# A change to a kernel

A Trainium2 kernel in raw Bass. Each change is traced through the code before it is run; then its result is given, and at the end why.

## The inputs

The reference program's inputs, by name, type and shape:

~~~text
L0_attn_inputs_embeds: float32 [8, 256, 128]
L0_attn_Wqkv: float32 [12, 384, 128]
L0_attn_bqkv: float32 [12, 384]
L0_attn_Wproj: float32 [12, 128, 128]
L0_attn_bproj: float32 [12, 128]
L0_ffn_q_w: float32 [128, 128]
L0_ffn_k_w: float32 [128, 128]
L0_ffn_v_w: float32 [128, 128]
L0_ffn_out_w: float32 [128, 128]
L0_ffn_gate_w: float32 [128, 128]
L0_ffn_gate_b: float32 [128]
L0_ffn_scale_w: float32 [16, 8]
L0_ffn_n1_g: float32 [128]
L0_ffn_n1_b: float32 [128]
L0_ffn_n2_g: float32 [128]
L0_ffn_n2_b: float32 [128]
L0_ffn_moe_gate_w: float32 [128, 8]
L0_ffn_moe_gate_b: float32 [8]
L0_ffn_w1: float32 [8, 128, 256]
L0_ffn_b1: float32 [8, 256]
L0_ffn_ln_g: float32 [8, 256]
L0_ffn_ln_b: float32 [8, 256]
L0_ffn_w2: float32 [8, 256, 128]
L0_ffn_b2: float32 [8, 128]
L0_ffn_res_scale: float32 [8]
~~~

## The kernel

This version passes the check below. Parts that the changes do not touch are left out, as marked.

~~~python
import numpy as np
import concourse.bass as bass
from concourse import mybir
from concourse.alu_op_type import AluOpType as ALU
from contextlib import ExitStack
fp32 = mybir.dt.float32
bf16 = mybir.dt.bfloat16
u32 = mybir.dt.uint32
ACT = mybir.ActivationFunctionType
AX = mybir.AxisListType
P = 128
B, T, C = 8, 256, 128
TT = T // P
NT = B * TT
L = 12
H = 16
HD = C // H
E, F = 8, 256
FC = F // P
GB = 4
Q4 = 4
QW = P // Q4
EPS = 1e-5
SCALE = float(np.float32(1.0) / np.sqrt(np.float32(HD)))
NS = (NT * P + (E - 1) * (P - 1)) // P
NX = NS + 2
NSLOT = 3
CBQ, CBP, CKT, CVT, CQT, CPT, CQN = 0, 1, 2, 2 + C, 2 + 2 * C, 2 + 3 * C, 2 + 4 * C
CQB = CQN + C
WCOLS = CQB
BQ = C + B
def build(nc, x_d, lw_d, lb_d, fw, consts, out_d):
    ctx = ExitStack()
    with ctx:
        def sb(name, shape, dt=fp32):
            return ctx.enter_context(nc.sbuf_tensor(name, shape, dt))
        def sem(name):
            return ctx.enter_context(nc.semaphore(name))
        X = sb("X", [P, B, TT, C])
        XT = sb("XT", [P, B, T])
        IR = sb("IR", [P, B, C])
        BR = sb("BR", [B, 2, 2 * C])
        KV = sb("KV", [P, 2 * C])
        MEAN = sb("MEAN", [P, B])
        MEAN0 = sb("MEAN0", [P, B])
        MSUM = sb("MSUM", [P, B])
        IDN = sb("IDN", [P, P])
        MASK = sb("MASK", [P, Q4, QW])
        DIAG = sb("DIAG", [B, B])
        AVG = sb("AVG", [P, P])
        arena = sb("ARENA", [P, 10752])
        at = [0]
        def piece(n, *dims):
            v = arena[:, at[0]:at[0] + n]
            at[0] += n
            names = "abcd"[:len(dims)]
            return v.rearrange(f"p ({' '.join(names)}) -> p {' '.join(names)}", **dict(zip(names, dims)))
        G = piece(B * C, B, C)
        RT = piece(B * C, B, C)
        IA = piece(2 * B * C, 2, B, C)
        U = piece(B * C, B, C)
        GV = piece(B * C, B, C)
        MF = piece(B * C, B, C)
        BT = piece(B * BQ, B, BQ)
        V8 = piece(B * C, B, C)
        WL = piece(2 * (WCOLS + B), 2, WCOLS + B)
        at[0] = 0
        HT = piece(NT * P, NT, P)
        QF = piece(NT * P, NT, P)
        QP = piece(3 * NT * P // 2, 3 * NT * P // 2).bitcast(bf16).rearrange("p (s t) -> p s t", s=3)
        KP = piece(3 * NT * P // 2, 3 * NT * P // 2).bitcast(bf16).rearrange("p (s t) -> p s t", s=3)
        KF = HT
        ON = HT
        OTS = sb("OTS", [P, 3, Q4, T])
        VT = sb("VT", [P, NT + TT, H, HD])
        VS = sb("VS", [P, NSLOT, TT, H, QW])
        PT = sb("PT", [P, 4, 2, T])
        STK = sb("STK", [P, 2, NSLOT, H, T], bf16)
        QS, KS = STK[:, 0], STK[:, 1]
        TH = sb("TH", [P, NT, P])
        X2 = sb("X2", [P, NT, C])
        NM = sb("NM", [P, NSLOT, H, TT])
        SHF = sb("SHF", [TT * H // 2, 2, P])
        SH = sb("SH", [TT * H // 2, 2, 3, P], bf16)
        RC = sb("RC", [P, 2, H])
        QW_ = {n: sb(n, [P, C]) for n in ("qw", "kw", "vw", "ow", "gw")}
        SWB = sb("SWB", [P, P])
        SWC = sb("SWC", [P, 1])
        GBH = sb("GBH", [P, 2])
        EM = sb("EM", [P, P])
        ROWS = sb("ROWS", [P, 4, C])
        MG = sb("MG", [P, E])
        ER = sb("ER", [P, 3, E])
        NH = sb("NH", [P, NT])
        ST = sb("ST", [P, NT, 6])
        MV = sb("MV", [P, NT, 2])
        VE = sb("VE", [P, NT])
        RS = sb("RS", [P, NT])
        OT = QF
        late = STK[:].rearrange("p a b c d -> p (a b c d)").bitcast(fp32)
        la = [0]
        def late_piece(n):
            la[0] += n
            return late[:, la[0] - n:la[0]]
        X2T = late_piece(NT * P)
        ACC = late_piece(NT * C).rearrange("p (n c) -> p n c", n=NT)
        XS = late_piece(4 * C).rearrange("p (u k c) -> p u k c", u=2, k=2)
        YS = late_piece(4 * C).rearrange("p (u k c) -> p u k c", u=2, k=2)
        XST = late_piece(4 * P).rearrange("p (u t) -> p u t", u=2)
        HN = late_piece(4 * F).rearrange("p (u k f) -> p u k f", u=2, k=2)
        GT = late_piece(4 * F).rearrange("p (u c t) -> p u c t", u=2, c=FC)
        W1 = sb("W1", [P, E, F])
        W2 = sb("W2", [P, E, FC, C])
        LNW = sb("LNW", [P, 2, FC, E])
        B1F = TH[0:3].rearrange("p n c -> p (n c)")
        B2F = X2[0:3, 0:E].rearrange("p n c -> p (n c)")
        B1P = sb("B1P", [P, E * F], bf16)
        B2P = sb("B2P", [P, E * C], bf16)
        ONE3 = sb("ONE3", [P, P], bf16)
        ALF = sb("ALF", [3, 2])
# ... lines 121 to 124 left out
        NB = sb("NB", [P, NT])
        vals = VT[:].rearrange("p n h d -> p (n h d)")
        va = [0]
        def value_piece(n, a, b):
            va[0] += n
            return vals[:, va[0] - n:va[0]].rearrange("p (a b) -> p a b", a=a)
        RT8 = [value_piece(NT * E, NT, E) for n in range(3)]
        OH = value_piece((NT + 1) * E, NT + 1, E)
        SUMS = [value_piece((NT // 2 + NT) * E, NT // 2 + NT, E) for _ in range(2)]
        BASE = value_piece(NT * E, NT, E)
        UNIT = value_piece(P * 2, 2, P)
        SC_ = value_piece(E * NT + E * E + NX, 1, E * NT + E * E + NX)[:, 0]
        FULL = value_piece(E * NT, E, NT)
        BEFORE = value_piece(E * E, E, E)
        LATER = value_piece(NX * (E - 2), NX, E - 2)
        TILES = SC_[:, 0:E * NT].rearrange("p (e k) -> p e k", e=E)
        LOWER = SC_[:, E * NT:E * NT + E * E].rearrange("p (e d) -> p e d", e=E)
        TILE = SC_[:, E * NT + E * E:]
        NTILE, START = sb("NTILE", [P, E]), sb("START", [P, E])
        SLOT, TEXP = sb("SLOT", [P, NT]), sb("TEXP", [P, NX])
        SLOTI = sb("SLOTI", [P, NT], u32)
        TEXPI = sb("TEXPI", [P, NX], u32)
        R1 = [sb(f"R1_{n}", [P, NT]) for n in range(6)]
        RSC = sb("RSC", [P, NT])
        WS = sb("WS", [P, NT])
        SW = sb("SW", [P, NT])
        PS = ctx.enter_context(nc.psum_tensor("PS", [P, 8, 512], fp32))
        scr = nc.dram_tensor("parts", (2, H, 3, HD, (NT + TT) * P), bf16).ap()
        xs_d = nc.dram_tensor("sorted_x2", (NS * P, C), fp32).ap()
        ys_d = nc.dram_tensor("sorted_outputs", (NS * P, C), fp32).ap()
        scm = nc.dram_tensor("shifts", (NSLOT, 3, H, T), bf16).ap()
        def bank(g, k):
            return PS[:, 4 * g + k, :]
        def batches(ap):
            return ap.rearrange("p (b c) -> p b c", b=GB)
        s_const = sem("const_loaded")
        s_x = sem("x_loaded")
        s_w = [sem(f"layer_weights_loaded_{u}") for u in range(2)]
        s_zero = sem("pool_constants_set")
        s_mrow = sem("mean_rows_summed")
        s_mcol = sem("mean_columns_summed")
        s_xc = sem("x_centred")
# ... lines 167 to 170 left out
        s_mean = sem("mean_ready")
# ... lines 172 to 217 left out
        s_scr = [sem(f"parts_stored_{u}") for u in range(2)]
        s_stk = [sem(f"stack_loaded_{u}") for u in range(NSLOT)]
        s_mxd = sem("max_scores_done")
        s_max = sem("maxima_taken")
# ... lines 222 to 228 left out
        s_qk = sem("scores_done")
# ... lines 230 to 234 left out
        s_rc = sem("sums_inverted")
        s_on = sem("outputs_normalised")
        s_we = sem("expert_weights_loaded")
        s_eb = sem("expert_bias_parts_ready")
        s_ebp = sem("b2_parts_ready")
        s_gbh = sem("half_gate_bias_ready")
        s_ott = sem("normalised_outputs_transposed")
        s_otc = sem("transposed_outputs_copied")
# ... lines 243 to 286 left out
        NPAIR = NS // 2
        assert NS % 2 == 0 and NPAIR % 2 == 1
        FINAL = [("expert", 0), ("expert", 1), ("block", 0), ("expert", 2), ("block", 1), ("expert", 3), ("block", 2), ("block", 3)]
        def tile_experts(engine, first, n):
            return nc.values_load_multi_w_load_instructions(
                TEXPI[0:1, bass.ds(first, n)], engines=(engine,), min_val=0, max_val=E - 2,
                skip_runtime_bounds_check_because="it counts E - 2 comparisons")[1]
        def alone(engine, semaphore, value):
            engine.wait_ge(semaphore, value)
            engine.nop(nofuse=True)
        XN = X[:].rearrange("p b t c -> p (b t) c")
        cols = lambda i: slice(4 * P * i, 4 * P * (i + 1))
        flat = lambda ap: ap.rearrange("p a c -> p (a c)")
        XTF = XT[:].rearrange("p b t -> p (b t)")
        SROW = 3 * QW
        KEXP, KMAX = SROW + 3, 2 * QW + HD
        @block.sync
        def _(sp):
            sp.dma_start(AVG[:], consts["avg"]).then_inc(s_const, 16)
            for i in range(4):
                sp.dma_start(X[:, 2 * i:2 * i + 2], x_d[2 * i:2 * i + 2].rearrange("b (p t) c -> p b t c", t=TT)).then_inc(s_x, 16)
            sp.dma_start(IDN[:], consts["ident"]).then_inc(s_const, 16)
            sp.dma_start(MASK[:], consts["mask"]).then_inc(s_const, 16)
            sp.dma_start(DIAG[:], consts["diag"]).then_inc(s_const, 16)
            sp.dma_start(B1F, fw["b1"].broadcast_to([3, E * F])).then_inc(s_eb, 16)
            sp.dma_start(ALF[:], consts["alf"]).then_inc(s_eb, 16)
            sp.dma_start(B2F, fw["b2"].broadcast_to([3, E * C])).then_inc(s_ebp, 16)
            for u in range(2):
                sp.dma_start(WL[:, u, 0:WCOLS], lw_d[u]).then_inc(s_w[u], 16)
                sp.dma_start(BR[:, u, :], lb_d[u:u + 1, :].broadcast_to([B, 2 * C])).then_inc(s_w[u], 16)
            sp.wait_ge(s_vsz, 1)
            sp.dma_start(xs_d.rearrange("(p n) c -> p (n c)", p=P), VS[:].rearrange("p a b c d -> p (a b c d)")[:, 0:NS * C]).then_inc(s_zf, 16)
# ... lines 319 to 321 left out
            with sp.Fori(0, L // 2 - 1) as i:
                for u in range(2):
                    sp.wait_ge(s_mean, 2 * i + u + 2)
                    sp.dma_start(WL[:, u, 0:WCOLS], lw_d[bass.ds(2 * i + u + 2, 1)].rearrange("l p c -> p (l c)")).then_inc(s_w[u], 16)
                    sp.dma_start(BR[:, u, :], lb_d[bass.ds(2 * i + u + 2, 1), :].broadcast_to([B, 2 * C])).then_inc(s_w[u], 16)
            for n, w in QW_.items():
                sp.dma_start(w[:], fw[n]).then_inc(s_wf, 16)
            sp.dma_start(SWC[:], fw["swc"]).then_inc(s_wf, 16)
            sp.dma_start(EM[:], consts["em"]).then_inc(s_wf, 16)
            sp.dma_start(GBH[:, 0:1], fw["gb"]).then_inc(s_we, 16)
            sp.dma_start(ROWS[:], fw["rows"].broadcast_to([P, 4 * C]).rearrange("p (r c) -> p r c", r=4)).then_inc(s_we, 16)
            sp.dma_start(ER[:], fw["er"].broadcast_to([P, 3 * E]).rearrange("p (r c) -> p r c", r=3)).then_inc(s_we, 16)
            sp.dma_start(MG[:], fw["mg"]).then_inc(s_we, 16)
            sp.dma_start(W1[:], fw["w1"]).then_inc(s_we, 16)
            sp.dma_start(W2[:], fw["w2"]).then_inc(s_we, 16)
            sp.dma_start(LNW[:], fw["lnw"]).then_inc(s_we, 16)
            def store_parts(half):
                sp.wait_ge(s_q3, 2 * half + 2)
                sp.wait_ge(s_k3, 2 * half + 2)
                t = slice(half * B // 2 * T, (half + 1) * B // 2 * T)
                for n, part in enumerate((QP, KP)):
                    for r in range(3):
                        sp.dma_start(scr[n, :, r, :, t], part[:, r, t]).then_inc(s_scr[half], 16)
            def load_stack(n, slot):
                tok = bass.ds(n * T, T)
                q = scr[0, :, :, :, tok].rearrange("h s d t -> s d h t")
                k = scr[1, :, :, :, tok].rearrange("h s d t -> (s d) h t")
                row = 0
                for part, times in ((0, 3), (1, 2), (2, 1)):
                    for _ in range(times):
                        sp.dma_start(QS[HD * row:HD * (row + 1), slot], q[part]).then_inc(s_stk[slot], 16)
                        row += 1
                row = 0
                for parts in (3, 2, 1):
                    sp.dma_start(KS[HD * row:HD * (row + parts), slot], k[0:HD * parts]).then_inc(s_stk[slot], 16)
                    row += parts
            def load_shift(n, slot, half):
                heads = slice(half * H // 2, (half + 1) * H // 2)
                sp.wait_ge(s_shd, 2 * n + half + 1)
                sp.dma_start(scm[slot, :, heads, :].rearrange("s h (q t) -> (h q) s t", q=TT), SH[:, half]).then_inc(s_shs[half], 16)
                sp.wait_ge(s_shs[half], 16 * (n + 1))
                sp.dma_start(QS[SROW:SROW + 3, slot, heads, :], scm[slot, :, heads, :]).then_inc(s_shl[half], 16)
            store_parts(0)
            sp.wait_ge(s_stk0, 5)
            sp.wait_ge(s_scr[0], 16 * 6)
            load_stack(0, 0)
            store_parts(1)
            for n in range(1, NSLOT):
                load_stack(n, n)
            sp.wait_ge(s_scr[1], 16 * 6)
            for half in range(2):
                load_shift(0, 0, half)
            def sp_step(i, c, last):
                b = NSLOT * i + c
                if not last and c > 0:
                    sp.wait_ge(s_qk, 16 * b)
                    load_stack(b + 2, (c + 2) % NSLOT)
                if not last:
                    for half in range(2):
                        load_shift(b + 1, (c + 1) % NSLOT, half)
            sp_step(0, 0, False)
            with sp.Fori(0, 2) as i:
                for u in range(3):
                    sp_step(i, 1 + u, False)
            sp.wait_ge(s_vs, NSLOT + 6)
            sp.dma_start(UNIT, consts["unit"].rearrange("p (a b) -> p a b", a=2)).then_inc(s_sc, 16)
            sp.dma_start(SC_, consts["slots"].broadcast_to([P, E * NT + E * E + NX])).then_inc(s_sc, 16)
            sp.wait_ge(s_sct, 16 * NT)
            def load_sorted(m, u):
                if not isinstance(m, int) or m > 1:
                    sp.wait_ge(s_xst, m + 1 - 2)
                sp.dma_start(XS[:, u], xs_d[bass.ds(2 * m * P, 2 * P)].rearrange("(k p) c -> p k c", k=2)).then_inc(s_xs[u], 16)
            def store_outputs(m, u):
                sp.wait_ge(s_yc, m + 1)
                sp.dma_start(ys_d[bass.ds(2 * m * P, 2 * P)].rearrange("(k p) c -> p k c", k=2), YS[:, u]).then_inc(s_ys[u], 16)
            for m in range(5):
                load_sorted(m, m % 2)
# ... lines 399 to 404 left out
            for i in range(4):
                sp.wait_ge(s_fo, i + 1)
                sp.dma_start(out_d[2 * i:2 * i + 2].rearrange("b (p t) c -> p b t c", t=TT),
                             ACC[:, 4 * i:4 * i + 4].rearrange("p (b t) c -> p b t c", t=TT)).then_inc(s_out, 16)
            sp.wait_ge(s_out, 64)
        @block.gpsimd
        def _(pool):
            nc.gpsimd.memset(B2P[:], 0.0).then_inc(s_ebp, 1)
            nc.gpsimd.memset(VS[:], 0.0).then_inc(s_vsz, 1)
            nc.gpsimd.memset(KV[:], 0.0).then_inc(s_zero, 1)
            nc.gpsimd.memset(V8[:], 0.0).then_inc(s_zero, 1)
            pool.wait_ge(s_const, 64)
            nc.gpsimd.tensor_copy(RT[:], IDN[:].unsqueeze(1).broadcast_to([P, B, C])).then_inc(s_zero, 1)
            nc.gpsimd.tensor_copy(IA[:, 1], IDN[:].unsqueeze(1).broadcast_to([P, B, C])).then_inc(s_zero, 1)
            nc.gpsimd.memset(NH[:], -0.5).then_inc(s_stk0, 1)
            nc.gpsimd.memset(VT[:, NT:], 0.0).then_inc(s_stk0, 1)
            nc.gpsimd.memset(STK[:].bitcast(u32), 0).then_inc(s_stk0, 1)
            pool.wait_ge(s_zf, 48)
            nc.gpsimd.memset(VS[:, :, :, :, HD:HD + 1], 1.0).then_inc(s_stk0, 1)
            pool.wait_ge(s_stk0, 4)
            nc.gpsimd.memset(KS[SROW:SROW + 3], 1.0).then_inc(s_stk0, 1)
            pool.wait_ge(s_stk0, 5)
            def rstd(i):
                t = slice(4 * i, 4 * i + 4)
                pool.wait_ge(s_mv, i + 1)
                nc.gpsimd.tensor_scalar(VE[:, t], MV[:, t, 1], EPS, None, ALU.add).then_inc(s_ve, 1)
                pool.wait_ge(s_ve, i + 1)
                nc.gpsimd.tensor_tensor(RS[:, t], VE[:, t], NH[:, t], ALU.pow).then_inc(s_rs, 1)
            for i in range(4):
                rstd(i)
            for half in range(2):
                for i in (2 * half, 2 * half + 1):
                    k, c = flat(KF)[:, cols(i)], cols(i)
                    pool.wait_ge(s_k1, i + 1)
                    nc.gpsimd.tensor_tensor(k, k, KP[:, 0, c], ALU.subtract).then_inc(s_k1r, 1)
                for i in (2 * half, 2 * half + 1):
# ... lines 441 to 443 left out
            def batch_values(b, slot):
                nc.gpsimd.tensor_copy(VS[:, slot, :, :, 0:HD], VT[:, bass.ds(b * TT, TT)]).then_inc(s_vs, 1)
            def shift_parts(n, half, first=False):
                m = 2 * n + half
                pool.wait_ge(s_shb, m + 1)
                if not first:
                    alone(pool, s_shs[half], 16 * n)
                else:
                    pool.wait_ge(s_vs, NSLOT)
                nc.gpsimd.tensor_copy(SH[:, half, 1], SHF[:, half]).then_inc(s_shc, 1)
                pool.wait_ge(s_shc, m + 1)
                nc.gpsimd.tensor_tensor(SH[:, half, 2], SHF[:, half], SH[:, half, 1], ALU.subtract).then_inc(s_shd, 1)
# ... lines 456 to 460 left out
            def pool_step(i, c):
                b = NSLOT * i + c
                if c > 0:
                    pool.wait_ge(s_pv, 8 * b)
                    alone(pool, s_shd, 2 * b + 2)
                    batch_values(b + 2, (c + 2) % NSLOT)
                    pool.wait_ge(s_vs, b + 3)
                for half in range(2):
                    shift_parts(b + 1, half)
# ... lines 470 to 484 left out
            def hidden_rstd(m, u):
                alone(pool, s_mv2, m + 1)
                nc.gpsimd.tensor_scalar(VE2[:, u], MV2[:, u, :, 1], EPS, None, ALU.add).then_inc(s_ve2, 1)
                alone(pool, s_ve2, m + 1)
                nc.gpsimd.tensor_tensor(RS2[:, u], VE2[:, u], NH[:, 0:2], ALU.pow).then_inc(s_rs2, 1)
# ... lines 490 to 493 left out
            def gather(i):
                for n in range(4 * i, 4 * i + 4):
                    nc.gpsimd.indirect_dma_start(ACC[:, n, :], None, ys_d, bass.IndirectOffsetOnAxis(SLOTI[:, n:n + 1], 0)).then_inc(s_got[i], 16)
            def late_rstd(k):
                part, i = FINAL[k]
                t = slice(4 * i, 4 * i + 4)
                pool.wait_ge(s_mv, 8 + k + 1)
                nc.gpsimd.tensor_scalar(VE[:, t], MV[:, t, 1], EPS, None, ALU.add).then_inc(s_ve, 1)
                pool.wait_ge(s_ve, 8 + k + 1)
                nc.gpsimd.tensor_tensor(RS[:, t], VE[:, t], NH[:, t], ALU.pow).then_inc(s_rs, 1)
                if part == "block":
                    pool.wait_ge(s_rs, 8 + k + 1)
                    nc.gpsimd.tensor_tensor(VE[:, t], MV[:, t, 0], RS[:, t], ALU.mult).then_inc(s_nb, 1)
                    pool.wait_ge(s_nb, 2 * i + 1)
                    nc.gpsimd.tensor_scalar(NB[:, t], VE[:, t], -1.0, None, ALU.mult).then_inc(s_nb, 1)
            for u in range(2):
                pool.wait_ge(s_ys[u], 16 + 16 * ((NPAIR + 1 - u) // 2))
            gather(0)
            gather(1)
# ... lines 513 to 519 left out
        def _(pe):
            mm = nc.tensor.matmul
            pe.wait_ge(s_const, 64)
            pe.wait_ge(s_x, 64)
            for g in range(2):
                for t in range(TT):
                    last = mm(batches(bank(g, 0)), AVG[:], X[:, GB * g:GB * (g + 1), t, :], start=t == 0, stop=t == TT - 1)
                last.then_inc(s_mrow, 1)
            for b in range(B):
                for t in range(TT):
                    last = mm(bank(0, 1)[:, b:b + 1], X[:, b, t, :], AVG[:, 0:1], start=t == 0, stop=t == TT - 1)
            last.then_inc(s_mcol, 1)
            pe.wait_ge(s_xc, 4)
            for g in range(2):
                for b in range(GB):
                    xb = X[:, GB * g + b]
                    for t in range(TT):
                        last = mm(bank(g, 2)[:, b * C:(b + 1) * C], xb[:, t, :], xb[:, t, :], start=t == 0, stop=t == TT - 1)
# ... lines 538 to 542 left out
            pe.wait_ge(s_xt, 4)
            pe.wait_ge(s_zero, 5)
            def rt_product(l, u, g):
                if g == 0:
                    pe.wait_ge(s_kv, l + 1)
                else:
                    pe.wait_ge(s_qb, l + 1)
                pe.wait_ge(s_rt, 2 * l + g + 1)
                for n in range(GB * g, GB * (g + 1)):
                    last = mm(bank(g, 3)[:, (n % GB) * C:(n % GB + 1) * C], IA[:, 1 - u, n, :], RT[:, n, :], start=True, stop=True)
                last.then_inc(s_r, 1)
            with pe.Fori(0, L // 2) as i:
                for u in range(2):
                    l = 2 * i + u
                    W = WL[:, u]
# ... lines 558 to 641 left out
            def max_scores(M, j, slot, loaded):
                pe.wait_ge(s_stk[slot], 144 * loaded)
                if M is not None:
                    pe.wait_ge(s_max, M - 1)
                for k in range(4):
                    h = 4 * (j // 2) + k
                    last = mm(PS[:, 2 * (j % 2) + k // 2, (k % 2) * T:(k % 2 + 1) * T],
                              QS[0:KMAX, slot, h, (j % 2) * P:(j % 2 + 1) * P], KS[0:KMAX, slot, h, :], start=True, stop=True)
                last.then_inc(s_mxd, 1)
            def shift_rows(n, half, slot):
                pe.wait_ge(s_max, 8 * n + 4 * half + 4)
                nm = NM[:, slot, half * H // 2:(half + 1) * H // 2, :].rearrange("p h q -> p (h q)")
                nc.tensor.transpose(PS[0:H, 7, 0:P], nm, IDN[:]).then_inc(s_mt, 1)
            def pv(b, j, slot, first):
                if j == 0:
                    pe.wait_ge(s_vs, b + 1)
                pe.wait_ge(s_exp, 16 * b + 2 * j + 2)
                if j % 2 == 0 and not (first and j == 0):
                    pe.wait_ge(s_ot, 4 * b + j // 2)
                for k in range(4):
                    last = mm(PS[QW * k:QW * (k + 1), 6, 0:T], VS[:, slot, j % 2, 4 * (j // 2) + k, :],
                              PT[:, (2 * j + k // 2) % 4, k % 2, :], start=j % 2 == 0, stop=j % 2 == 1)
                last.then_inc(s_pv, 1)
            def out_tokens(b, qt, slot):
                pe.wait_ge(s_ot, 4 * b + 4)
                for g in range(Q4):
                    last = nc.tensor.transpose(PS[:, 7, g * P:(g + 1) * P], OTS[:, slot, g, qt * P:(qt + 1) * P], IDN[:])
                last.then_inc(s_tr, 1)
# ... lines 670 to 673 left out
                    shift_rows(0, 0, 0)
            pe.wait_ge(s_shb, 1)
            shift_rows(0, 1, 0)
            for j in range(3):
                max_scores(8 + j, j, 1, 1)
            def pe_step(i, c, first=False, last=False):
                b, r = NSLOT * i + c, c % NSLOT
                for j in range(8):
                    if not last:
                        a = c + (1 if j < 5 else 2)
                        max_scores(8 * b + j + 11, (j + 3) % 8, a % NSLOT, i + a // NSLOT + 1)
                    if j % 4 == 0:
                        pe.wait_ge(s_shl[j // 4], 16 * b + 16)
                    for k in (0, 1):
                        if not (first and j == 0):
                            pe.wait_ge(s_exp, 16 * b + 2 * j + k - 1)
                        for hh in (0, 1):
                            h = 4 * (j // 2) + 2 * k + hh
                            o = mm(PS[:, 4 + k, hh * T:(hh + 1) * T], KS[0:KEXP, r, h, (j % 2) * P:(j % 2 + 1) * P],
                                   QS[0:KEXP, r, h, :], start=True, stop=True)
                        o.then_inc(s_qk, 1)
                    if j > 0:
                        pv(b, j - 1, r, first)
                    elif not first:
                        pv(b - 1, 7, (c - 1) % NSLOT, False)
                    if j == 2 and not last:
                        pe.wait_ge(s_shb, 2 * b + 2)
                        shift_rows(b + 1, 0, (c + 1) % NSLOT)
                    if j == 3 and not first:
                        pe.wait_ge(s_shb, 16 if last else 2 * b + 3)
                        out_tokens(b - 1, 0, (c - 1) % NSLOT)
                    if j == 5 and not first:
                        pe.wait_ge(s_on, 2 * b - 1)
                        out_tokens(b - 1, 1, (c - 1) % NSLOT)
                    if j == 6 and not last:
                        if first:
                            pe.wait_ge(s_shb, 3)
                        else:
                            pe.wait_ge(s_on, 2 * b)
                        shift_rows(b + 1, 1, (c + 1) % NSLOT)
# ... lines 714 to 720 left out
                pe.wait_ge(s_on, 14 + qt)
                out_tokens(7, qt, 7 % NSLOT)
            pe.wait_ge(s_on, 16)
            pe.wait_ge(s_max, 67)
            for i in range(4):
                for k in range(4):
                    last = nc.tensor.transpose(PS[:, i, k * P:(k + 1) * P], ON[:, 4 * i + k, :], IDN[:])
# ... lines 728 to 754 left out
            def turn_x(h, u):
                pe.wait_ge(s_xs[u], 16 * h + 16)
                for k in range(2):
                    last = nc.tensor.transpose(PS[:, 4 + u, k * P:(k + 1) * P], XS[:, u, k], IDN[:])
                last.then_inc(s_xst, 1)
            def hidden(m, u, x):
                pe.wait_ge(s_xsc, m + 1)
                for k in range(2):
                    out = PS[:, u, k * F:(k + 1) * F]
                    mm(out, ONE3[:], B1P[:, bass.ds(x[k] * F, F)], start=True, stop=False)
                    last = mm(out, XST[:, u, k * P:(k + 1) * P], W1[:, bass.ds(x[k], 1), :].rearrange("p o f -> p (o f)"),
                              start=False, stop=True)
                last.then_inc(s_h1, 1)
            def turn_hidden(m, u):
                pe.wait_ge(s_nrm, m + 1)
                for c in range(FC):
                    for k in range(2):
                        last = nc.tensor.transpose(PS[:, 2 + u, (2 * c + k) * P:(2 * c + k + 1) * P], HN[:, u, k, c * P:(c + 1) * P], IDN[:])
                last.then_inc(s_td, 1)
            def output(m, u, x):
                pe.wait_ge(s_gl, m + 1)
                for k in range(2):
                    out = PS[:, 6 + u, k * C:(k + 1) * C]
                    mm(out, ONE3[:], B2P[:, bass.ds(x[k] * C, C)], start=True, stop=False)
                    for c in range(FC):
                        last = mm(out, GT[:, u, c, k * P:(k + 1) * P], W2[:, bass.ds(x[k], 1), c, :].rearrange("p o c -> p (o c)"),
                                  start=False, stop=c == FC - 1)
                last.then_inc(s_y, 1)
            pe.wait_ge(s_eb, 40)
            pe.wait_ge(s_ebp, 22)
            pe.wait_ge(s_te, 1)
            x = tile_experts(mybir.EngineType.PE, 0, 4)
            turn_x(0, 0)
# ... lines 788 to 861 left out
            def copy_out(b, g, slot):
                act.wait_ge(s_pv, 8 * b + 2 * g + 2)
                copy(OTS[:, slot, g, :], PS[:, 6, 0:T]).then_inc(s_ot, 1)
# ... lines 865 to 895 left out
            def gelu(m, u, x):
                alone(act, s_td, m + 1)
                for k in range(2):
                    for c in range(FC):
                        o = nc.scalar.activation(GT[:, u, c, k * P:(k + 1) * P], PS[:, 2 + u, (2 * c + k) * P:(2 * c + k + 1) * P], ACT.Gelu,
                                                 scale=LNW[:, 0, c, bass.ds(x[k], 1)], bias=LNW[:, 1, c, bass.ds(x[k], 1)])
                o.then_inc(s_gl, 1)
            def copy_output(h, u, m):
                act.wait_ge(s_ys[u], 16 * h + 16)
                act.wait_ge(s_y, m + 1)
                copy(YS[:, u].rearrange("p k c -> p (k c)"), PS[:, 6 + u, 0:2 * C]).then_inc(s_yc, 1)
# ... lines 907 to 923 left out
        @block.vector
        def _(dve):
            tt = nc.vector.tensor_tensor
            nc.vector.memset(ONE3[:], 0.0).then_inc(s_eb, 1)
            nc.vector.memset(B1P[:].bitcast(u32), 0).then_inc(s_eb, 1)
            dve.wait_ge(s_eb, 34)
            nc.vector.memset(ONE3[0:3, :], 1.0).then_inc(s_eb, 1)
            dve.wait_ge(s_ebp, 17)
            for full, parts, done, k in ((B1F, B1P, s_eb, 35), (B2F, B2P, s_ebp, 17)):
                nc.vector.tensor_copy(parts[0:3], full).then_inc(done, 1)
                dve.wait_ge(done, k + 1)
                nc.vector.scalar_tensor_tensor(full, parts[0:3], ALF[:, 0:1], full, ALU.mult, ALU.add).then_inc(done, 1)
                dve.wait_ge(done, k + 2)
                nc.vector.tensor_copy(parts[0:3], full).then_inc(done, 1)
                dve.wait_ge(done, k + 3)
                nc.vector.scalar_tensor_tensor(full, parts[0:3], ALF[:, 1:2], full, ALU.mult, ALU.add).then_inc(done, 1)
                dve.wait_ge(done, k + 4)
                nc.vector.tensor_copy(parts[0:3], full).then_inc(done, 1)
            for g in range(2):
                dve.wait_ge(s_mrow, g + 1)
                for t in range(TT):
                    xg = X[:, GB * g:GB * (g + 1), t, :]
                    if g == 0 and t == 0:
                        dve.wait_ge(s_mcol, 1)
                    tt(xg, xg, batches(bank(g, 0)), ALU.subtract).then_inc(s_xc, 1)
            nc.vector.tensor_copy(MEAN[:], bank(0, 1)[:, 0:B]).then_inc(s_mean, 1)
            nc.vector.tensor_copy(MEAN0[:], bank(0, 1)[:, 0:B]).then_inc(s_zero, 1)
            for g in range(2):
                dve.wait_ge(s_gram, g + 1)
                nc.vector.tensor_copy(G[:, GB * g:GB * (g + 1), :], batches(bank(g, 2))).then_inc(s_g, 1)
            dve.wait_ge(s_zero, 5)
            with dve.Fori(0, L // 2) as i:
                for u in range(2):
# ... lines 957 to 959 left out
                    dve.wait_ge(s_qbd, l + 1)
                    nc.vector.tensor_scalar(WL[:, u, CQB:CQB + B], bank(1, 3)[:, 0:B], WL[:, u, CBQ:CBQ + 1], None, ALU.add).then_inc(s_qb, 1)
                    dve.wait_ge(s_kv, l + 1)
                    for g in range(2):
                        tt(V8[0:B, GB * g:GB * (g + 1)], KV[0:B, C:].unsqueeze(1).broadcast_to([B, GB, C]),
                           DIAG[:, GB * g:GB * (g + 1)].unsqueeze(2).broadcast_to([B, GB, C]), ALU.mult).then_inc(s_v8, 1)
                    for g in range(2):
                        dve.wait_ge(s_k, 2 * l + g + 1)
# ... lines 968 to 997 left out
            def statistics(src, i, k0):
                for k in range(4):
                    o = nc.vector.bn_stats(ST[:, 4 * i + k, :], src(k))
                o.then_inc(s_st, 1)
                dve.wait_ge(s_st, k0 + i + 1)
                for k in range(4):
                    o = nc.vector.bn_aggr(MV[:, 4 * i + k, :], ST[:, 4 * i + k, :])
                o.then_inc(s_mv, 1)
# ... lines 1006 to 1034 left out
            def take_max(M, j, slot):
                dve.wait_ge(s_mxd, M + 1)
                g = 4 * (j // 2)
                nc.vector.tensor_reduce(NM[:, slot, g:g + 4, j % 2],
                                        PS[:, 2 * (j % 2):2 * (j % 2) + 2, :].rearrange("p k (h t) -> p (k h) t", h=2),
                                        AX.X, ALU.max, negate=True).then_inc(s_max, 1)
            def shift_part(n, half, first=False):
                m = 2 * n + half
                dve.wait_ge(s_mt, m + 1)
                if not first:
                    dve.wait_ge(s_shs[half], 16 * n)
                nc.vector.tensor_copy(SH[:, half, 0], PS[0:H, 7, 0:P]).then_inc(s_sha, 1)
                dve.wait_ge(s_sha, m + 1)
                tt(SHF[:, half], PS[0:H, 7, 0:P], SH[:, half, 0], ALU.subtract).then_inc(s_shb, 1)
            def normalise(b, qt):
                dve.wait_ge(s_tr, 2 * b + qt + 1)
                o = PS[:, 7, :].rearrange("p (h d) -> p h d", d=QW)
                nc.vector.reciprocal(RC[:, qt, :], o[:, :, HD]).then_inc(s_rc, 1)
                dve.wait_ge(s_rc, 2 * b + qt + 1)
                tt(ON[:, bass.ds(2 * b + qt, 1), :].rearrange("p o (h d) -> p (o h) d", d=HD), o[:, :, 0:HD],
                   RC[:, qt, :].unsqueeze(2).broadcast_to([P, H, HD]), ALU.mult).then_inc(s_on, 1)
            for j in range(8):
                take_max(j, j, 0)
                if j == 5:
                    shift_part(0, 0, True)
            shift_part(0, 1, True)
            for j in range(3):
                take_max(8 + j, j, 1)
            def dve_step(i, c, first=False, last=False):
                b = NSLOT * i + c
                for j in range(8):
                    if not last:
                        take_max(8 * b + j + 11, (j + 3) % 8, (c + (1 if j < 5 else 2)) % NSLOT)
                    if j == 2 and not last:
                        shift_part(b + 1, 0)
                    if j == 3 and not first:
                        normalise(b - 1, 0)
                    if j == 5 and not first:
                        normalise(b - 1, 1)
                    if j == 6 and not last:
                        shift_part(b + 1, 1)
# ... lines 1076 to 1082 left out
            dve.wait_ge(s_we, 16 * 7)
            nc.vector.tensor_scalar(GBH[:, 1:2], GBH[:, 0:1], 0.5, None, ALU.mult).then_inc(s_gbh, 1)
            for i in range(4):
                dve.wait_ge(s_tg, i + 1)
# ... lines 1087 to 1109 left out
            def link(ins):
                chain[0] += 1
                ins.then_inc(s_rch, 1)
                dve.wait_ge(s_rch, chain[0])
# ... lines 1114 to 1168 left out
            def copy_x(m, u):
                dve.wait_ge(s_xst, m + 1)
                if not isinstance(m, int) or m > 1:
                    dve.wait_ge(s_h1, m + 1 - 2)
                nc.vector.tensor_copy(XST[:, u], PS[:, 4 + u, 0:2 * P]).then_inc(s_xsc, 1)
            def hidden_statistics(m, u):
                dve.wait_ge(s_h1, m + 1)
                for k in range(2):
                    o = nc.vector.bn_stats(ST2[:, u, k, :], PS[:, u, k * F:(k + 1) * F])
                o.then_inc(s_st2, 1)
                alone(dve, s_st2, m + 1)
                for k in range(2):
                    o = nc.vector.bn_aggr(MV2[:, u, k, :], ST2[:, u, k, :])
                o.then_inc(s_mv2, 1)
            def hidden_normalise(m, u):
                dve.wait_ge(s_rs2, m + 1)
                for k in range(2):
                    o = nc.vector.tensor_scalar(HN[:, u, k, :], PS[:, u, k * F:(k + 1) * F], MV2[:, u, k, 0:1], RS2[:, u, k:k + 1],
                                                ALU.subtract, ALU.mult)
                o.then_inc(s_nrm, 1)
# ... lines 1189 to 1224 left out
def host_consts():
    mask = np.zeros((P, Q4, QW), np.float32)
    for i in range(P):
        q = i // QW
        a = (i % QW) // HD * HD
        mask[i, q, a:a + HD] = SCALE
    return {"avg": np.full((P, P), 1.0 / T, np.float32), "ident": np.eye(P, dtype=np.float32), "mask": mask,
            "diag": (np.eye(B) * T).astype(np.float32),
            "alf": np.array([[0, 0], [-1, 0], [-1, -1]], np.float32),
            "unit": np.concatenate([np.triu(np.ones((P, P)), 1), np.ones((P, P))], axis=1).astype(np.float32),
            "slots": np.concatenate([np.tile(P * np.arange(NT), E), np.tril(np.ones((E, E)), -1).reshape(-1), np.arange(NX)])[None].astype(np.float32),
            "em": np.kron(np.eye(H), np.ones((HD, HD))).astype(np.float32)}
def layer_pack(Wqkv, bqkv, Wproj, bproj):
    t = lambda a: np.swapaxes(a, 1, 2)
    Wq, Wk, Wv = Wqkv[:, :C], Wqkv[:, C:2 * C], Wqkv[:, 2 * C:]
    lw = np.ascontiguousarray(np.concatenate([bqkv[:, :C, None], bproj[:, :, None], t(Wk), t(Wv), t(Wq), t(Wproj), Wq], axis=2))
    return lw, np.ascontiguousarray(bqkv[:, C:])
def kernel(**inputs):
# ... lines 1243 to 1263 left out
    aps = {k[3:]: nc.dram_tensor(k, v.shape, mybir.dt.from_np(v.dtype), kind="ExternalInput").ap() for k, v in arrays.items()}
    out = nc.dram_tensor("out", (B, T, C), fp32, kind="ExternalOutput").ap()
# ... lines 1266 to 1269 left out
~~~

## The check

Each version is built for the chip and then run in the instruction-level simulator with its race detector on. The run must end, and the outputs must be finite and agree with the reference within bounds. A version can fail by a data race, a semaphore race, a deadlock, NaN or inf, wrong values, a read of memory that it has not written, or a refusal by the build. The simulator fills memory that was never written with NaN and refuses most reads of bytes that still belong to an earlier tile.

## Change 1, to the kernel above

~~~diff
--- before.py
+++ after.py
@@ -113,6 +113,7 @@
         W2 = sb("W2", [P, E, FC, C])
         LNW = sb("LNW", [P, 2, FC, E])
         B1F = TH[0:3].rearrange("p n c -> p (n c)")
+        TAKE = PT[0:3].rearrange("p a b c -> p (a b c)")
         B2F = X2[0:3, 0:E].rearrange("p n c -> p (n c)")
         B1P = sb("B1P", [P, E * F], bf16)
         B2P = sb("B2P", [P, E * C], bf16)
@@ -158,7 +159,7 @@
         def batches(ap):
             return ap.rearrange("p (b c) -> p b c", b=GB)
         s_const = sem("const_loaded")
-        s_x = sem("x_loaded")
+        s_x = [sem(f"x_loaded_{u}") for u in range(2)]
         s_w = [sem(f"layer_weights_loaded_{u}") for u in range(2)]
         s_zero = sem("pool_constants_set")
         s_mrow = sem("mean_rows_summed")
@@ -235,8 +236,8 @@
         s_rc = sem("sums_inverted")
         s_on = sem("outputs_normalised")
         s_we = sem("expert_weights_loaded")
-        s_eb = sem("expert_bias_parts_ready")
-        s_ebp = sem("b2_parts_ready")
+        s_eb = sem("expert_biases_loaded")
+        s_zb = sem("expert_bias_steps")
         s_gbh = sem("half_gate_bias_ready")
         s_ott = sem("normalised_outputs_transposed")
         s_otc = sem("transposed_outputs_copied")
@@ -304,13 +305,13 @@
         def _(sp):
             sp.dma_start(AVG[:], consts["avg"]).then_inc(s_const, 16)
             for i in range(4):
-                sp.dma_start(X[:, 2 * i:2 * i + 2], x_d[2 * i:2 * i + 2].rearrange("b (p t) c -> p b t c", t=TT)).then_inc(s_x, 16)
+                sp.dma_start(X[:, 2 * i:2 * i + 2], x_d[2 * i:2 * i + 2].rearrange("b (p t) c -> p b t c", t=TT)).then_inc(s_x[i // 2], 16)
             sp.dma_start(IDN[:], consts["ident"]).then_inc(s_const, 16)
             sp.dma_start(MASK[:], consts["mask"]).then_inc(s_const, 16)
             sp.dma_start(DIAG[:], consts["diag"]).then_inc(s_const, 16)
             sp.dma_start(B1F, fw["b1"].broadcast_to([3, E * F])).then_inc(s_eb, 16)
             sp.dma_start(ALF[:], consts["alf"]).then_inc(s_eb, 16)
-            sp.dma_start(B2F, fw["b2"].broadcast_to([3, E * C])).then_inc(s_ebp, 16)
+            sp.dma_start(B2F, fw["b2"].broadcast_to([3, E * C])).then_inc(s_eb, 16)
             for u in range(2):
                 sp.dma_start(WL[:, u, 0:WCOLS], lw_d[u]).then_inc(s_w[u], 16)
                 sp.dma_start(BR[:, u, :], lb_d[u:u + 1, :].broadcast_to([B, 2 * C])).then_inc(s_w[u], 16)
@@ -342,47 +343,54 @@
                 for n, part in enumerate((QP, KP)):
                     for r in range(3):
                         sp.dma_start(scr[n, :, r, :, t], part[:, r, t]).then_inc(s_scr[half], 16)
-            def load_stack(n, slot):
-                tok = bass.ds(n * T, T)
-                q = scr[0, :, :, :, tok].rearrange("h s d t -> s d h t")
-                k = scr[1, :, :, :, tok].rearrange("h s d t -> (s d) h t")
+            def load_queries(n, slot):
+                q = scr[0, :, :, :, bass.ds(n * T, T)].rearrange("h s d t -> s d h t")
                 row = 0
                 for part, times in ((0, 3), (1, 2), (2, 1)):
                     for _ in range(times):
                         sp.dma_start(QS[HD * row:HD * (row + 1), slot], q[part]).then_inc(s_stk[slot], 16)
                         row += 1
+            def load_keys(n, slot):
+                k = scr[1, :, :, :, bass.ds(n * T, T)].rearrange("h s d t -> (s d) h t")
                 row = 0
                 for parts in (3, 2, 1):
                     sp.dma_start(KS[HD * row:HD * (row + parts), slot], k[0:HD * parts]).then_inc(s_stk[slot], 16)
                     row += parts
-            def load_shift(n, slot, half):
+            def store_shift(n, slot, half):
                 heads = slice(half * H // 2, (half + 1) * H // 2)
                 sp.wait_ge(s_shd, 2 * n + half + 1)
                 sp.dma_start(scm[slot, :, heads, :].rearrange("s h (q t) -> (h q) s t", q=TT), SH[:, half]).then_inc(s_shs[half], 16)
+            def load_shift(n, slot, half):
+                heads = slice(half * H // 2, (half + 1) * H // 2)
                 sp.wait_ge(s_shs[half], 16 * (n + 1))
                 sp.dma_start(QS[SROW:SROW + 3, slot, heads, :], scm[slot, :, heads, :]).then_inc(s_shl[half], 16)
             store_parts(0)
             sp.wait_ge(s_stk0, 5)
             sp.wait_ge(s_scr[0], 16 * 6)
-            load_stack(0, 0)
+            load_queries(0, 0)
+            load_keys(0, 0)
             store_parts(1)
-            for n in range(1, NSLOT):
-                load_stack(n, n)
+            load_queries(1, 1)
+            load_keys(1, 1)
+            store_shift(0, 0, 0)
+            load_shift(0, 0, 0)
+            store_shift(0, 0, 1)
+            def sp_step(i, c):
+                b = NSLOT * i + c
+                if c > 0:
+                    sp.wait_ge(s_qk, 16 * b)
+                load_keys(b + 2, (c + 2) % NSLOT)
+                load_shift(b, c % NSLOT, 1)
+                load_queries(b + 2, (c + 2) % NSLOT)
+                store_shift(b + 1, (c + 1) % NSLOT, 0)
+                load_shift(b + 1, (c + 1) % NSLOT, 0)
+                store_shift(b + 1, (c + 1) % NSLOT, 1)
+            sp_step(0, 0)
             sp.wait_ge(s_scr[1], 16 * 6)
-            for half in range(2):
-                load_shift(0, 0, half)
-            def sp_step(i, c, last):
-                b = NSLOT * i + c
-                if not last and c > 0:
-                    sp.wait_ge(s_qk, 16 * b)
-                    load_stack(b + 2, (c + 2) % NSLOT)
-                if not last:
-                    for half in range(2):
-                        load_shift(b + 1, (c + 1) % NSLOT, half)
-            sp_step(0, 0, False)
             with sp.Fori(0, 2) as i:
                 for u in range(3):
-                    sp_step(i, 1 + u, False)
+                    sp_step(i, 1 + u)
+            load_shift(7, 7 % NSLOT, 1)
             sp.wait_ge(s_vs, NSLOT + 6)
             sp.dma_start(UNIT, consts["unit"].rearrange("p (a b) -> p a b", a=2)).then_inc(s_sc, 16)
             sp.dma_start(SC_, consts["slots"].broadcast_to([P, E * NT + E * E + NX])).then_inc(s_sc, 16)
@@ -409,13 +417,29 @@
             sp.wait_ge(s_out, 64)
         @block.gpsimd
         def _(pool):
-            nc.gpsimd.memset(B2P[:], 0.0).then_inc(s_ebp, 1)
             nc.gpsimd.memset(VS[:], 0.0).then_inc(s_vsz, 1)
             nc.gpsimd.memset(KV[:], 0.0).then_inc(s_zero, 1)
             nc.gpsimd.memset(V8[:], 0.0).then_inc(s_zero, 1)
             pool.wait_ge(s_const, 64)
             nc.gpsimd.tensor_copy(RT[:], IDN[:].unsqueeze(1).broadcast_to([P, B, C])).then_inc(s_zero, 1)
             nc.gpsimd.tensor_copy(IA[:, 1], IDN[:].unsqueeze(1).broadcast_to([P, B, C])).then_inc(s_zero, 1)
+            for a in (ONE3, B1P, B2P):
+                nc.gpsimd.memset(a[:], 0.0).then_inc(s_zb, 1)
+            pool.wait_ge(s_zb, 3)
+            nc.gpsimd.memset(ONE3[0:3, :], 1.0).then_inc(s_zb, 1)
+            pool.wait_ge(s_eb, 48)
+            done = 4
+            for full, parts in ((B1F, B1P), (B2F, B2P)):
+                for r in range(3):
+                    nc.gpsimd.tensor_copy(parts[0:3], full).then_inc(s_zb, 1)
+                    done += 1
+                    if r < 2:
+                        pool.wait_ge(s_zb, done)
+                        nc.gpsimd.tensor_scalar(TAKE[:, 0:full.shape[1]], parts[0:3], ALF[:, r:r + 1], None, ALU.mult).then_inc(s_zb, 1)
+                        pool.wait_ge(s_zb, done + 1)
+                        nc.gpsimd.tensor_tensor(full, full, TAKE[:, 0:full.shape[1]], ALU.add).then_inc(s_zb, 1)
+                        pool.wait_ge(s_zb, done + 2)
+                        done += 2
             nc.gpsimd.memset(NH[:], -0.5).then_inc(s_stk0, 1)
             nc.gpsimd.memset(VT[:, NT:], 0.0).then_inc(s_stk0, 1)
             nc.gpsimd.memset(STK[:].bitcast(u32), 0).then_inc(s_stk0, 1)
@@ -520,17 +544,17 @@
         def _(pe):
             mm = nc.tensor.matmul
             pe.wait_ge(s_const, 64)
-            pe.wait_ge(s_x, 64)
             for g in range(2):
+                pe.wait_ge(s_x[g], 32)
                 for t in range(TT):
                     last = mm(batches(bank(g, 0)), AVG[:], X[:, GB * g:GB * (g + 1), t, :], start=t == 0, stop=t == TT - 1)
                 last.then_inc(s_mrow, 1)
-            for b in range(B):
-                for t in range(TT):
-                    last = mm(bank(0, 1)[:, b:b + 1], X[:, b, t, :], AVG[:, 0:1], start=t == 0, stop=t == TT - 1)
-            last.then_inc(s_mcol, 1)
-            pe.wait_ge(s_xc, 4)
+                for b in range(GB):
+                    for t in range(TT):
+                        last = mm(bank(g, 1)[:, b:b + 1], X[:, GB * g + b, t, :], AVG[:, 0:1], start=t == 0, stop=t == TT - 1)
+                last.then_inc(s_mcol, 1)
             for g in range(2):
+                pe.wait_ge(s_xc, 2 * g + 2)
                 for b in range(GB):
                     xb = X[:, GB * g + b]
                     for t in range(TT):
@@ -674,14 +698,14 @@
                     shift_rows(0, 0, 0)
             pe.wait_ge(s_shb, 1)
             shift_rows(0, 1, 0)
-            for j in range(3):
+            for j in range(2):
                 max_scores(8 + j, j, 1, 1)
             def pe_step(i, c, first=False, last=False):
                 b, r = NSLOT * i + c, c % NSLOT
                 for j in range(8):
                     if not last:
-                        a = c + (1 if j < 5 else 2)
-                        max_scores(8 * b + j + 11, (j + 3) % 8, a % NSLOT, i + a // NSLOT + 1)
+                        a = c + (1 if j < 6 else 2)
+                        max_scores(8 * b + j + 10, (j + 2) % 8, a % NSLOT, i + a // NSLOT + 1)
                     if j % 4 == 0:
                         pe.wait_ge(s_shl[j // 4], 16 * b + 16)
                     for k in (0, 1):
@@ -721,7 +745,7 @@
                 pe.wait_ge(s_on, 14 + qt)
                 out_tokens(7, qt, 7 % NSLOT)
             pe.wait_ge(s_on, 16)
-            pe.wait_ge(s_max, 67)
+            pe.wait_ge(s_max, 66)
             for i in range(4):
                 for k in range(4):
                     last = nc.tensor.transpose(PS[:, i, k * P:(k + 1) * P], ON[:, 4 * i + k, :], IDN[:])
@@ -780,8 +804,7 @@
                         last = mm(out, GT[:, u, c, k * P:(k + 1) * P], W2[:, bass.ds(x[k], 1), c, :].rearrange("p o c -> p (o c)"),
                                   start=False, stop=c == FC - 1)
                 last.then_inc(s_y, 1)
-            pe.wait_ge(s_eb, 40)
-            pe.wait_ge(s_ebp, 22)
+            pe.wait_ge(s_zb, 18)
             pe.wait_ge(s_te, 1)
             x = tile_experts(mybir.EngineType.PE, 0, 4)
             turn_x(0, 0)
@@ -924,30 +947,17 @@
         @block.vector
         def _(dve):
             tt = nc.vector.tensor_tensor
-            nc.vector.memset(ONE3[:], 0.0).then_inc(s_eb, 1)
-            nc.vector.memset(B1P[:].bitcast(u32), 0).then_inc(s_eb, 1)
-            dve.wait_ge(s_eb, 34)
-            nc.vector.memset(ONE3[0:3, :], 1.0).then_inc(s_eb, 1)
-            dve.wait_ge(s_ebp, 17)
-            for full, parts, done, k in ((B1F, B1P, s_eb, 35), (B2F, B2P, s_ebp, 17)):
-                nc.vector.tensor_copy(parts[0:3], full).then_inc(done, 1)
-                dve.wait_ge(done, k + 1)
-                nc.vector.scalar_tensor_tensor(full, parts[0:3], ALF[:, 0:1], full, ALU.mult, ALU.add).then_inc(done, 1)
-                dve.wait_ge(done, k + 2)
-                nc.vector.tensor_copy(parts[0:3], full).then_inc(done, 1)
-                dve.wait_ge(done, k + 3)
-                nc.vector.scalar_tensor_tensor(full, parts[0:3], ALF[:, 1:2], full, ALU.mult, ALU.add).then_inc(done, 1)
-                dve.wait_ge(done, k + 4)
-                nc.vector.tensor_copy(parts[0:3], full).then_inc(done, 1)
             for g in range(2):
                 dve.wait_ge(s_mrow, g + 1)
                 for t in range(TT):
                     xg = X[:, GB * g:GB * (g + 1), t, :]
-                    if g == 0 and t == 0:
-                        dve.wait_ge(s_mcol, 1)
+                    if t == 0:
+                        dve.wait_ge(s_mcol, g + 1)
                     tt(xg, xg, batches(bank(g, 0)), ALU.subtract).then_inc(s_xc, 1)
-            nc.vector.tensor_copy(MEAN[:], bank(0, 1)[:, 0:B]).then_inc(s_mean, 1)
-            nc.vector.tensor_copy(MEAN0[:], bank(0, 1)[:, 0:B]).then_inc(s_zero, 1)
+            for M, done in ((MEAN0, s_zero), (MEAN, s_mean)):
+                for g in range(2):
+                    o = nc.vector.tensor_copy(M[:, GB * g:GB * (g + 1)], bank(g, 1)[:, 0:GB])
+                o.then_inc(done, 1)
             for g in range(2):
                 dve.wait_ge(s_gram, g + 1)
                 nc.vector.tensor_copy(G[:, GB * g:GB * (g + 1), :], batches(bank(g, 2))).then_inc(s_g, 1)
@@ -1058,13 +1068,13 @@
                 if j == 5:
                     shift_part(0, 0, True)
             shift_part(0, 1, True)
-            for j in range(3):
+            for j in range(2):
                 take_max(8 + j, j, 1)
             def dve_step(i, c, first=False, last=False):
                 b = NSLOT * i + c
                 for j in range(8):
                     if not last:
-                        take_max(8 * b + j + 11, (j + 3) % 8, (c + (1 if j < 5 else 2)) % NSLOT)
+                        take_max(8 * b + j + 10, (j + 2) % 8, (c + (1 if j < 6 else 2)) % NSLOT)
                     if j == 2 and not last:
                         shift_part(b + 1, 0)
                     if j == 3 and not first:
~~~

### Trace

1. The hunks, in order.
 - New view `TAKE` over `PT[0:3]`. `s_x` becomes two semaphores. `s_ebp` goes and `s_zb` arrives.
 - SP: X loads go to `s_x[i // 2]`, and all bias loads go to `s_eb`.
 - SP: `load_stack` is split into queries and keys, `load_shift` into store and load. The step is reordered, and the `s_scr[1]` wait comes later.
 - Pool takes over the bias splitting.
 - PE: the means go per group into `bank(0,1)` and `bank(1,1)`, with `s_xc` waits at 2 and 4.
 - PE and DVE: the maxima lead shrinks from 3 to 2, with end count 66. PE waits `s_zb` 18.
 - DVE: the bias code is removed, and MEAN0 is now copied before MEAN.

2. X loading. DMAs i=0,1 give `s_x[0]` 32 and i=2,3 give `s_x[1]` 32. PE waits 32 for g, which reads batches 4g..4g+3. Each wait needs the full total of its semaphore, so no partial DMA count can satisfy it.

3. Means. For g=0 PE writes banks 0 and 1; for g=1, banks 4 and 5. Each column in `bank(g,1)` is a finished two-matmul group before the next `start`. The start clears bits over the bank but not data, as the Trainium skill's PSUM page states, so earlier columns survive. DVE centres group 0 after `s_mrow` 1 and `s_mcol` 1, so PE's reads of X group 0 are complete; PE is then reading group 1 only. DVE reads bank 0 while PE is on 4 and 5. Gram g=0 waits `s_xc` 2, both t of group 0; g=1 waits 4. DVE may read bank 4 while PE writes bank 2: different banks.

4. Does swapping MEAN0 and MEAN open a gap? `s_zero` reaches 5 from KV, V8, RT, IA and MEAN0. MEAN's copies may still be reading banks 1 and 5 at that point. Before, `s_zero` 5 implied both copies. The G copies follow MEAN on the in-order vector queue, so a PE wait on `s_g` or `s_mean` covers them. The first layer's matmuls, and the banks used by the X transposes in lines 538 to 542, are left out. Nothing printed writes bank 1 or 5 early; this stays a residual risk. One increment on the second copy of each pair is sound because the vector queue is strict FIFO.

5. Bias steps on Pool. Three memsets give `s_zb` 3, waited. The ONE3 memset makes 4. First copy 5, wait 5; product 6, wait 6; add 7, wait 7; copy 8, wait 8; 9, 10 waited; third copy 11. B2: copy 12, wait 12, and on to 15, 17; the last copy gives 18. PE waits 18, the total. Every cross-instruction dependence on Pool (copy to product, product to add, add to copy) has its wait. `s_eb` 48 is three DMAs, ALF included.

6. Operands. TAKE has 4·2·256 = 2048 columns; `full` is 2048, then 1024. All are SBUF, so Pool may use them. ALF[:, r] is [3,1] with rows 0, -1, -1 and then 0, 0, -1. Product plus add equals the old fused operation, since multiplying by 0 or -1 is exact.

7. Who else touches PT, TH and X2? PT is filled for the exponentials only after stacks load; SP waits `s_stk0` 5, incremented by Pool after the bias code. TAKE's final read is waited by Pool (`s_zb` 17) before that. The last copy, which reads X2, precedes Pool's `s_stk0` and `s_rs` work, and B1F's last read is covered by wait 12. The late writers of TH and X2 are left out, but attention depends on those Pool increments.

8. Maxima count. Prologue M = 0..9. In step b, M = 8b+j+10. j=0 gives batch b+1 index 2; j=5 gives index 7; j=6 gives 8b+16 = batch b+2 index 0. Parity of M and `(j + 2) % 8` agree, and `s_max` M-1 protects the bank pair. `shift_rows(b+1,0)` at j=2 needs 8b+12, met by M=8b+11 at j=1. At j=6 it needs 8b+16, met by M=8b+15 at j=5. Total 10 + 7·8 = 66, equal to the final wait.
 Step b=6 (i=1, c=3), j=6: a=5, slot 2, loaded 3, so 432. SP loads slot 2 for batches 2, 5 and 8, at 9 DMAs each.

9. SP order, as a deadlock question. Prologue: stacks 0 and 1, store and load of (0,0), store (0,1). `s_shd` 2 needs maxima 0..7 only, slot 0. PE's M=8,9 need slot 1, already issued. `sp_step(0,0)`: keys 2, load shift (0,1), queries 2, then the wait `s_shd` 3 from PE step 0 j=2. PE j=4 needs `s_shl[1]` 16, issued earlier. PE j=6 needs slot 2, also issued. Then `s_shd` 4 follows from j=6. Middle, b=3: the wait `s_qk` 48 is met once batch 2 finishes. PE's batch 3 j=0 needs `s_shl[0]` 64, issued in step 2; j=4 needs `s_shl[1]` 64, issued in step 3 after its `s_qk` wait. No cycle. End: `load_shift(7,1,1)` waits `s_shs[1]` 128, whose store is in step 6; PE batch 7 j=4 needs 128.

10. Overwrites. `load_keys(b+2)` writes slot (b-1)%3, free after `s_qk` 16b. Late `load_shift(b,1)` writes heads 8..15, rows 96..98, while PE scores heads 0..7 for j<4. Max scores read rows 0..71, disjoint from 96..98. `scm[slot]` for b+1 was last loaded for b-2, whose load PE awaited before finishing those scores.

11. Does the later `s_scr[1]` wait expose unwritten scratch? Batches 0..3 are in half 0. Step 0 loads batch 2; the `s_scr[1]` wait precedes step 1 (batch 3) and step 2 (batch 4). Closed.

12. Semaphore ambiguity. `s_shl[0]` for b+1 is issued after `s_shd` 2b+3, hence after PE's j=2 of b, past its wait of 16b+16. `s_shl[1]` for b+1 comes after `s_qk` 16(b+1), past j=4, up to batch 6; for batch 7 it comes after `s_shd` 16, past j=6 of batch 6. `s_shs[1]`: store (b+1,1) is issued after `load_shift(b,1)` waited for store (b,1); Pool's and DVE's waits of 16(b+1) precede the `s_shd` it needs. `s_stk[slot]` reloads come after that slot's scores.

13. Weighing. No printed line gives a fault. The riskiest new access is the half-1 shift load beside running scores; `pe.wait_ge(s_shl[j // 4], 16 * b + 16)` and the disjoint heads close it. The remaining doubt is who first reuses `bank(1,1)` in left-out lines. The forecast is a pass.

Verdict before the run: it passes the check (chance of passing: 84 in 100).

### Result

The version passed the check.

## Why change 1 passed

A near version deadlocked:

~~~text
DeadlockException: Deadlock detected!
simulate(): machine quiescent with 6 timeline(s) still parked — deadlock:
  Core 0: DVE waits for PE, PE waits for SP, SP waits for PL, PL waits for DVE.
  The program has branches, so an instruction said to be still to come may never run.
  Core 0: DVE is stuck at I-3975 (TensorReduce, kernel.py:1040): max_scores_done (Sem172) is 24 and must be >= 25. PE I-1462 (Matmult, kernel.py:664) adds 1 on each pass of its loop, and PE is stuck in that loop at I-1616; 23 more instructions would add to it.
[cut]
~~~

From that version to this one (the hunks that bear on the fault; 5 others are left out):

~~~diff
--- before.py
+++ after.py
@@ -353,12 +351,16 @@
                         sp.dma_start(QS[HD * row:HD * (row + 1), slot], q[part]).then_inc(s_stk[slot], 16)
                         row += 1
+            def load_keys(n, slot):
+                k = scr[1, :, :, :, bass.ds(n * T, T)].rearrange("h s d t -> (s d) h t")
                 row = 0
                 for parts in (3, 2, 1):
                     sp.dma_start(KS[HD * row:HD * (row + parts), slot], k[0:HD * parts]).then_inc(s_stk[slot], 16)
                     row += parts
-            def load_shift(n, slot, half):
+            def store_shift(n, slot, half):
                 heads = slice(half * H // 2, (half + 1) * H // 2)
                 sp.wait_ge(s_shd, 2 * n + half + 1)
                 sp.dma_start(scm[slot, :, heads, :].rearrange("s h (q t) -> (h q) s t", q=TT), SH[:, half]).then_inc(s_shs[half], 16)
+            def load_shift(n, slot, half):
+                heads = slice(half * H // 2, (half + 1) * H // 2)
                 sp.wait_ge(s_shs[half], 16 * (n + 1))
                 sp.dma_start(QS[SROW:SROW + 3, slot, heads, :], scm[slot, :, heads, :]).then_inc(s_shl[half], 16)
@@ -366,22 +368,28 @@
             sp.wait_ge(s_stk0, 5)
             sp.wait_ge(s_scr[0], 16 * 6)
-            load_stack(0, 0)
+            load_queries(0, 0)
+            load_keys(0, 0)
             store_parts(1)
-            load_stack(1, 1)
-            for half in range(2):
-                load_shift(0, 0, half)
-            load_stack(2, 2)
-            sp.wait_ge(s_scr[1], 16 * 6)
+            load_queries(1, 1)
+            load_keys(1, 1)
+            store_shift(0, 0, 0)
+            load_shift(0, 0, 0)
+            store_shift(0, 0, 1)
             def sp_step(i, c):
                 b = NSLOT * i + c
-                for half in range(2):
-                    load_shift(b + 1, (c + 1) % NSLOT, half)
                 if c > 0:
                     sp.wait_ge(s_qk, 16 * b)
-                    load_stack(b + 2, (c + 2) % NSLOT)
+                load_keys(b + 2, (c + 2) % NSLOT)
+                load_shift(b, c % NSLOT, 1)
+                load_queries(b + 2, (c + 2) % NSLOT)
+                store_shift(b + 1, (c + 1) % NSLOT, 0)
+                load_shift(b + 1, (c + 1) % NSLOT, 0)
+                store_shift(b + 1, (c + 1) % NSLOT, 1)
             sp_step(0, 0)
+            sp.wait_ge(s_scr[1], 16 * 6)
             with sp.Fori(0, 2) as i:
                 for u in range(3):
                     sp_step(i, 1 + u)
+            load_shift(7, 7 % NSLOT, 1)
             sp.wait_ge(s_vs, NSLOT + 6)
             sp.dma_start(UNIT, consts["unit"].rearrange("p (a b) -> p a b", a=2)).then_inc(s_sc, 16)
@@ -697,6 +705,6 @@
                 for j in range(8):
                     if not last:
-                        a = c + (1 if j < 5 else 2)
-                        max_scores(8 * b + j + 11, (j + 3) % 8, a % NSLOT, i + a // NSLOT + 1)
+                        a = c + (1 if j < 6 else 2)
+                        max_scores(8 * b + j + 10, (j + 2) % 8, a % NSLOT, i + a // NSLOT + 1)
                     if j % 4 == 0:
                         pe.wait_ge(s_shl[j // 4], 16 * b + 16)
~~~

The place most likely to break is the circle between the SP loads and PE's early maxima. In every `pe_step` but the last, `max_scores` for batch b+2, index 0, comes before `shift_rows(b + 1, 1, ...)`. So SP must issue stack b+2 without waiting for `s_shd` 2b+4.

The near version's `sp_step` put both `load_shift(b + 1, ...)` calls before `load_stack(b + 2, ...)`. In step b=1, SP therefore waited for `s_shd` 6 before loading stack 3. At j=5, PE reached M = 8+5+11 = 24, which needs `s_stk[0]` at 144·2 = 288. `shift_rows(2, 1, ...)` stood later, at j=6. DVE's `take_max(24)` needs `s_mxd` 25 and found 24, exactly as the message says. Pool's link is likely `s_shb` 6, since the message names only the engines.

Here `load_keys(b + 2, ...)` and `load_queries(b + 2, ...)` precede both stores for b+1. Between them, `load_shift(b, c % NSLOT, 1)` waits only for a store issued at the end of the previous step.

The shorter lead alone would not cure it: at j=6 `max_scores` still precedes `shift_rows` (not run). The rule comes from the code and the message: a queue must issue a load before it waits on work that needs that load.

On a chip. No chip run of this version is shown, and a pass in the simulator leaves that open.

The trace in hindsight. The forecast was right. Step 9 decided it: it runs SP's queue against PE's waits and finds stack 2 issued before `s_shd` 4 is needed. Its middle trip, b=3, checks the shift loads but does not spell out the j=6 stack need; the printed order closes it, since `load_queries(5, 2)` precedes both stores for batch 4. Steps 8, 10 and 12 recount correctly: 66 maxima, 432 for slot 2, rows 0..71 against 96..98. Steps 4 and 7 rested partly on left-out lines; the pass settles for the simulator the doubts over the early reuse of `bank(1, 1)` and over the late writers of TH and X2.

To carry over. When a change reorders loads on an in-order queue or shifts how far a consumer runs ahead, check for each wait on that queue whether the work it awaits comes, on the other engine, after an instruction that needs a load placed behind the wait.
